# A change to a kernel

A Trainium2 kernel in raw Bass. Each change is traced through the code before it is run; then its result is given, and at the end why.

## The inputs

From the reference program:

~~~python
kernel_name = 'mk_adj_seq_d1_adj_r2_4a3624'
_drawn_inputs = setup_inputs
def setup_inputs(seed: int=0):
    np.random.seed(seed)
    _w = jnp.asarray
    def _rec_inputs():
        import jax
        import jax.numpy as jnp
        _gk = jax.random.key(seed)
        x = -0.0005207 + 1.001 * jax.random.normal(jax.random.fold_in(_gk, 1), (4096, 256), jnp.float32)
        _a = jax.random.bernoulli(jax.random.fold_in(_gk, 2), 0.00195312, (4096, 4096))
        _a = jnp.logical_or(_a, jnp.swapaxes(_a, -1, -2))
        _a = jnp.logical_or(_a, jnp.eye(4096, dtype=bool))
        adj = _a.astype(jnp.int32)
        return (x, adj)
    x, adj = _rec_inputs()
    def _L0_gnn_setup():
        import jax, jax.numpy as jnp
        import numpy as np
        N, DIM = (2048, 256)
        F_OUT = DIM // 8
        HID = int(DIM * 2.0)
        ALPHA = 0.2
        MASK_VAL = -9000000000000000.0
        def _layernorm(x, g, b, eps=1e-05):
            mu = x.mean(-1, keepdims=True)
            var = ((x - mu) ** 2).mean(-1, keepdims=True)
            return (x - mu) * jax.lax.rsqrt(var + eps) * g + b
        key = jax.random.key(seed)
        ks = jax.random.split(key, 8)
        x = jax.random.normal(ks[0], (N, DIM), jnp.float32)
        adj = jax.random.randint(ks[1], (N, N), 0, 2, jnp.int32)
        W = jax.random.normal(ks[2], (DIM, F_OUT), jnp.float32) * 0.1
        a = jax.random.normal(ks[3], (2 * F_OUT, 1), jnp.float32) * 0.1
        fc_w = jax.random.normal(ks[4], (DIM, F_OUT), jnp.float32) * 0.1
        fc_b = jnp.zeros((DIM,), jnp.float32)
        ln1_g = jnp.ones((DIM,), jnp.float32)
        ln1_b = jnp.zeros((DIM,), jnp.float32)
        ln2_g = jnp.ones((DIM,), jnp.float32)
        ln2_b = jnp.zeros((DIM,), jnp.float32)
        fc1_w = jax.random.normal(ks[5], (HID, DIM), jnp.float32) * 0.05
        fc1_b = jnp.zeros((HID,), jnp.float32)
        fc2_w = jax.random.normal(ks[6], (DIM, HID), jnp.float32) * 0.05
        fc2_b = jnp.zeros((DIM,), jnp.float32)
        return dict(x=x, adj=adj, W=W, a=a, fc_w=fc_w, fc_b=fc_b, ln1_g=ln1_g, ln1_b=ln1_b, ln2_g=ln2_g, ln2_b=ln2_b, fc1_w=fc1_w, fc1_b=fc1_b, fc2_w=fc2_w, fc2_b=fc2_b)
    _L0_gnn_all = _L0_gnn_setup()
    _L0_gnn_in = {k: v for k, v in _L0_gnn_all.items() if k in ('W', 'a', 'fc_w', 'fc_b', 'ln1_g', 'ln1_b', 'ln2_g', 'ln2_b', 'fc1_w', 'fc1_b', 'fc2_w', 'fc2_b')}
    del _L0_gnn_all
    return {'x': x, 'adj': adj, 'L0_gnn_W': _L0_gnn_in['W'], 'L0_gnn_a': _L0_gnn_in['a'], 'L0_gnn_fc_w': _L0_gnn_in['fc_w'], 'L0_gnn_fc_b': _L0_gnn_in['fc_b'], 'L0_gnn_ln1_g': _L0_gnn_in['ln1_g'], 'L0_gnn_ln1_b': _L0_gnn_in['ln1_b'], 'L0_gnn_ln2_g': _L0_gnn_in['ln2_g'], 'L0_gnn_ln2_b': _L0_gnn_in['ln2_b'], 'L0_gnn_fc1_w': _L0_gnn_in['fc1_w'], 'L0_gnn_fc1_b': _L0_gnn_in['fc1_b'], 'L0_gnn_fc2_w': _L0_gnn_in['fc2_w'], 'L0_gnn_fc2_b': _L0_gnn_in['fc2_b']}
def setup_inputs(seed=0):
    import zlib
    import numpy as np
    out = dict(_drawn_inputs(seed))
    spreads = {'L0_gnn_fc_b': (0.0, 0.1),
     'L0_gnn_ln1_g': (1.0, 0.2),
     'L0_gnn_ln1_b': (0.0, 0.1),
     'L0_gnn_ln2_g': (1.0, 0.2),
     'L0_gnn_ln2_b': (0.0, 0.1),
     'L0_gnn_fc1_b': (0.0, 0.1),
     'L0_gnn_fc2_b': (0.0, 0.1)}
    factors = {}
    for name, (base, spread) in spreads.items():
        noise = np.random.default_rng([zlib.crc32(name.encode()), seed]).standard_normal(out[name].shape)
        drawn = base * np.exp(spread * noise) if base else spread * noise
        out[name] = jnp.asarray(drawn.astype(out[name].dtype))
    for name, factor in factors.items():
        out[name] = (out[name] * factor).astype(out[name].dtype)
    return out
~~~

## The kernel

This version passes the check below. Parts that the changes do not touch are left out, as marked.

~~~python
from contextlib import ExitStack, contextmanager
import concourse.bass as bass
from concourse import mybir
ALU = mybir.AluOpType
ACT = mybir.ActivationFunctionType
AX = mybir.AxisListType
BF16 = mybir.dt.bfloat16
F32 = mybir.dt.float32
I32 = mybir.dt.int32
P = 128
N = 4096
DIM = 256
KT = DIM // P
F = 32
FE = F + 1
HID = 512
HT = HID // P
T = N // P
GT = 4
GR = GT * P
G = T // GT
UB = 4
U = T // UB
RING = 4
PARTS = 3
VC = PARTS * FE
EPS = 1e-5
ALPHA = 0.2
RSQRT_MAGIC = 0x5F3759DF
NEWTON = 3
MAX_SPREAD = 60.0
MASKED = -9e15
UNBOUND = 3e38
TB = 4
BY_SCALAR = (1, 2, 4, 5, 7)
LN1_G, LN1_B, LN2_G, LN2_B, FC1_B = 0, 2, 4, 6, 8
PARAMS = 12
def at_least(engine, semaphore, value):
    if not isinstance(value, int) or value > 0:
        engine.wait_ge(semaphore, value)
def build(nc, x, adj_t, adj_rows, w, w_t, a2, fc_wt, fc1_wt, fc2_wt, fc2_b, params, out):
    with ExitStack() as ctx:
        def sb(name, shape, dtype):
            return ctx.enter_context(nc.sbuf_tensor(name, shape, dtype))
        def sem(name):
            return ctx.enter_context(nc.semaphore(name))
        bank = [ctx.enter_context(nc.psum_tensor(f"bank{i}", [P, 512], F32)) for i in range(8)]
        acc = [bank[0:2], bank[2:4]]
        post = bank[4:8]
        ident = sb("ident", [P, P], F32)
        ones = sb("ones", [P, P], F32)
        par = sb("par", [P, PARAMS], F32)
        w_ext = sb("w_ext", [P, KT, F + 2], F32)
        wt_sb = sb("wt_sb", [F, DIM], F32)
        a2_sb = sb("a2_sb", [F, 2], F32)
        fc_sb = sb("fc_sb", [FE, DIM], F32)
        fc1_sb = sb("fc1_sb", [P, KT, HID], F32)
        fc2_sb = sb("fc2_sb", [P, HT, DIM], F32)
        fc2b_sb = sb("fc2b_sb", [P, DIM], F32)
        x_sb = sb("x_sb", [P, T, DIM], F32)
        srow = sb("srow", [P, N], F32)
        wh = sb("wh", [P, T, FE], F32)
        sd = sb("sd", [P, 2, T], F32)
        neg_d = sb("neg_d", [P, T], F32)
        bd = sb("bd", [P, 2, T], F32)
        ac = sb("ac", [P, T, 2], F32)
        val = sb("val", [P, T, 3 * VC], BF16)
        wh_sum = sb("wh_sum", [P, FE], F32)
        stats = sb("stats", [P, T, 6], F32)
        mv = sb("mv", [P, T, 2], F32)
        rstd = sb("rstd", [P, T], F32)
# ... lines 72 to 74 left out
        ti = sb("ti", [P, T], I32)
        adj = sb("adj", [P, RING, UB * GR], I32)
        non = sb("non", [P, RING, UB, GR], BF16)
        pos = sb("pos", [P, RING, UB, GR], BF16)
        every = sb("every", [P, RING, UB, GR], BF16)
        xn = sb("xn", [P, GT, DIM], F32)
        mlp = sb("mlp", [P, GT, DIM], F32)
        x_t = sb("x_t", [P, KT, GR], F32)
        hid = sb("hid", [P, HT, GR], F32)
        red = sb("red", [P, GT, 2, FE], F32)
        scl = sb("scl", [P, GT, 2, FE], F32)
# ... lines 86 to 88 left out
        res = sb("res", [P, GT, DIM], F32)
        hp_t = sb("hp_t", [FE, GR], F32)
        empty = sb("empty", [P, GT], F32)
        rden = sb("rden", [P, GT], F32)
        dg = sb("dg", [P, GT, P], F32)
        sm = sb("sm", [P, 2], F32)
        gmx = sb("gmx", [P, 2], F32)
        nb = sb("nb", [P, 2], F32)
        uu = sb("uu", [P, 3, T], F32)
        wide = sb("wide", [P, 1], I32)
        row_adj = adj[:].rearrange("p (s a) n -> p s (a n)", s=2)
        score = pos[:].rearrange("p r b i -> p (r b i)").bitcast(F32)
        limit = non[:].rearrange("p r b i -> p (r b i)").bitcast(F32)
        score_t = every[:].rearrange("p r b i -> p (r b i)").bitcast(F32)
        neg_max = sb("neg_max", [P, 2], F32)
        wsum = sb("wsum", [P, FE], F32)
        ln_rows = (xn, x1)
        ln_t = (x_t[:], res[:].rearrange("p a b -> p (a b)").rearrange("p (k i) -> p k i", k=KT))
        diag = (dg[:], mlp[:].rearrange("p a b -> p (a b)")[:, 0:GR].rearrange("p (u i) -> p u i", u=GT))
        prod = hid[:, 0:3, :].rearrange("p a b -> p (a b)")[:, 0:T * FE].rearrange("p (t c) -> p t c", c=FE)
        prod2 = sb("prod2", [P, T, FE], F32)
        s_x = [sem(f"x_landed{i}") for i in range(G)]
        s_w = sem("weights_landed")
        s_w2 = sem("mlp_weights_landed")
        s_const = sem("constants_ready")
        s_stats = sem("stats_ready")
        s_step = sem("vector_step")
        s_wa = sem("w_a_done")
        s_wext = sem("w_ext_ready")
        s_rstd = sem("rstd_ready")
        s_xn1 = sem("ln1_rows_ready")
        s_xt1 = sem("ln1_transposed")
        s_xt1c = sem("ln1_transposed_copied")
        s_wh = sem("wh_done")
        s_whc = sem("wh_copied")
        s_dg = sem("diagonals_ready")
        s_srow = sem("source_row_done")
        s_srowc = sem("source_row_copied")
        s_mx = sem("maxima_ready")
        s_mxb = sem("maxima_spread")
        s_nb = sem("guard_ready")
        s_arg = sem("row_arguments_ready")
        s_exp = sem("exponentials_ready")
        s_left = sem("rest_to_split_ready")
        s_part = sem("parts_ready")
        s_minus = sem("minus_parts_ready")
        s_wsum = sem("tile_sum_ready")
        s_whsum = sem("node_sum_done")
# ... lines 137 to 178 left out
        def part(i, q):
            base = 2 * VC * i + FE * q
            return val[:, :, base:base + FE]
        n_scalar = len(BY_SCALAR)
        n_vector = U - n_scalar
        def everies(g, k):
            if k < 0:
                g, k = g - 1, k + U
            by_scalar = sum(u <= k for u in BY_SCALAR)
            return n_vector * g + (k + 1 - by_scalar), n_scalar * g + by_scalar
        @contextmanager
        def exact_pass(engine):
            engine.wait_ge(s_wide, 1)
            is_wide = engine.value_load(wide[0:1, 0:1], min_val=0, max_val=1)
            with engine.If(is_wide == 1):
                engine.wait_ge(s_wrote, 16 * G)
                yield
            with engine.Else():
                engine.wait_ge(s_wide, 1)
        block = ctx.enter_context(nc.Block())
        @block.sync
        def _(sp):
            for c in range(G):
                sp.dma_start(x_sb[:, GT * c:GT * c + GT, :], x_v[:, GT * c:GT * c + GT, :]).then_inc(s_x[c], 16)
            def load(g, k):
                at_least(sp, s_non, U * g + k + 1 - RING)
                sp.dma_start(adj[:, k % RING, :], adj_t[g, k]).then_inc(s_adj[k % RING], 16)
            def store(p):
                sp.wait_ge(s_out, 2 * p + 2)
                sp.dma_start(out_v[:, bass.ts(p, GT), :], res[:]).then_inc(s_wrote, 16)
            for g in range(3):
                for k in range(U):
# ... lines 211 to 220 left out
            with exact_pass(sp):
                with sp.Fori(0, G) as q:
                    p = q + G
                    for u in range(GT):
                        sp.wait_ge(s_eread, GT * q + u + 1)
                        sp.dma_start(row_adj[:, u % 2, :], adj_rows[q, u]).then_inc(s_erow[u % 2], 16)
                    sp.wait_ge(s_out, 2 * p + 2)
                    sp.dma_start(out_v[:, bass.ts(q, GT), :], res[:]).then_inc(s_wrote, 16)
                sp.wait_ge(s_wrote, 16 * 2 * G)
        @block.gpsimd
        def _(pool):
            nc.gpsimd.memset(ident[:], 0.0).then_inc(s_const, 1)
            nc.gpsimd.memset(ones[:], 1.0).then_inc(s_const, 1)
            nc.gpsimd.memset(wh[:, :, F:FE], 1.0).then_inc(s_const, 1)
            nc.gpsimd.memset(hp[:], 0.0).then_inc(s_const, 1)
            pool.wait_ge(s_const, 4)
            nc.gpsimd.affine_select(out=ident[:], in_=ident[:], compare_op=ALU.not_equal, fill=1.0, base=0,
                                    pattern=[[-1, P]], channel_multiplier=1).then_inc(s_const, 1)
            pool.wait_ge(s_const, 5)
            def diagonals(c):
                pool.wait_ge(s_whc, 2 * c + 2)
                at_least(pool, s_srow, c - 1)
                nc.gpsimd.tensor_tensor(
                    diag[c % 2], ident[:].unsqueeze(1).to_broadcast([P, GT, P]),
                    sd[:, 0, bass.ts(c, GT)].unsqueeze(2).to_broadcast([P, GT, P]), ALU.mult).then_inc(s_dg, 1)
            for c in range(G):
                diagonals(c)
            def normalise(p):
                pool.wait_ge(s_ln2, p + 1)
                at_least(pool, s_xt, KT * p)
                nc.gpsimd.tensor_tensor(xn[:], x1[:], mv2[:, :, 0:1].to_broadcast([P, GT, DIM]),
                                        ALU.subtract).then_inc(s_cen, 1)
                pool.wait_ge(s_cen, p + 1)
                nc.gpsimd.tensor_tensor(xn[:], xn[:], rstd2[:].unsqueeze(2).to_broadcast([P, GT, DIM]),
                                        ALU.mult).then_inc(s_xn, 1)
            def add_bias(p):
                at_least(pool, s_wrote, 16 * p)
                nc.gpsimd.tensor_tensor(res[:], x1[:], fc2b_sb[:].unsqueeze(1).to_broadcast([P, GT, DIM]),
                                        ALU.add).then_inc(s_bias, 1)
            def add_mlp(p):
                pool.wait_ge(s_bias, p + 1)
                for h in range(2):
                    pool.wait_ge(s_mlpc, 2 * p + h + 1)
                    half = res[:, 2 * h:2 * h + 2, :]
                    nc.gpsimd.tensor_tensor(half, half, mlp[:, 2 * h:2 * h + 2, :], ALU.add).then_inc(s_out, 1)
            pool.wait_ge(s_w2, 16 * 4)
            normalise(0)
            add_bias(0)
            with pool.Fori(1, G) as p:
                normalise(p)
                add_mlp(p - 1)
                add_bias(p)
            add_mlp(G - 1)
            with exact_pass(pool):
                with pool.Fori(G, 2 * G) as p:
                    normalise(p)
                    add_bias(p)
                    add_mlp(p)
        @block.scalar
        def _(act):
            act.dma_start(par[:], params).then_inc(s_w, 16)
            act.dma_start(wt_sb[:], w_t).then_inc(s_w, 16)
            act.dma_start(a2_sb[:], a2).then_inc(s_w, 16)
            act.dma_start(w_ext[:, :, 0:F], w.rearrange("(k p) f -> p k f", p=P)).then_inc(s_w, 16)
            act.dma_start(fc_sb[:], fc_wt).then_inc(s_w2, 16)
            act.dma_start(fc1_sb[:], fc1_wt.rearrange("(k p) m -> p k m", p=P)).then_inc(s_w2, 16)
# ... lines 287 to 289 left out
            act.wait_ge(s_w, 64)
            nc.scalar.activation(w_ext[:, :, F:F + 2], post[0][:, 0:2 * KT].rearrange("p (k c) -> p k c", k=KT),
                                 ACT.Copy).then_inc(s_wext, 1)
            def mask(g, k):
                n = U * g + k
                act.wait_ge(s_adj[k % RING], 16 * ((U // RING) * g + k // RING + 1))
                at_least(act, s_pos, n + 1 - RING)
                at_least(act, s_every_v, everies(g, k - RING)[0])
                nc.scalar.activation(non[:, k % RING, :, :], adj[:, k % RING, :].rearrange("p (b i) -> p b i", b=UB),
                                     ACT.Relu, bias=1.0, scale=-1.0).then_inc(s_non, 1)
                if k in BY_SCALAR:
                    act.wait_ge(s_non, n + 1)
                    at_least(act, s_mm, n + 1 - RING)
                    nc.scalar.activation(every[:, k % RING, :, :], non[:, k % RING, :, :], ACT.Relu,
                                         bias=1.0, scale=-1.0).then_inc(s_every_s, 1)
            def ln1_copy(c):
                at_least(act, s_wh, c - 1)
                for k in range(KT):
                    act.wait_ge(s_xt1, KT * c + k + 1)
                    nc.scalar.activation(ln_t[c % 2][:, k, :], bank[2 * (c % 2) + k][:], ACT.Identity,
                                         bias=par[:, LN1_B + k:LN1_B + k + 1],
                                         scale=par[:, LN1_G + k:LN1_G + k + 1]).then_inc(s_xt1c, 1)
            def source_copy(c):
                act.wait_ge(s_srow, c + 1)
                nc.scalar.activation(srow[:, bass.ts(c, GR)], post[2 + c % 2][:], ACT.Copy).then_inc(s_srowc, 1)
            for c in range(G):
                ln1_copy(c)
                if c > 1:
                    source_copy(c - 2)
                if c >= G - RING:
                    mask(0, c - (G - RING))
            source_copy(G - 2)
            source_copy(G - 1)
            act.wait_ge(s_nb, 1)
            nc.scalar.activation(bd[:, 0, :], sd[:, 1, :], ACT.Exp, bias=nb[:, 0:1]).then_inc(s_exp, 1)
            nc.scalar.activation(bd[:, 1, :], sd[:, 1, :], ACT.Exp, bias=nb[:, 1:2], scale=ALPHA).then_inc(s_exp, 1)
            act.wait_ge(s_arg, 1)
            nc.scalar.activation(ac[:, :, 0], uu[:, 0, :], ACT.Exp).then_inc(s_exp, 1)
            nc.scalar.activation(ac[:, :, 1], uu[:, 1, :], ACT.Exp).then_inc(s_exp, 1)
            for q in range(PARTS):
                for i in range(2):
                    act.wait_ge(s_left, 2 * q + i + 1)
                    nc.scalar.activation(part(i, q), (prod, prod2[:])[i], ACT.Copy).then_inc(s_part, 1)
            def hp_copy(p):
                act.wait_ge(s_hpt, p + 1)
                at_least(act, s_fc, 2 * p)
                nc.scalar.activation(hp_t[:], post[0][0:FE, :], ACT.Copy).then_inc(s_hptc, 1)
            def ln2_copy(p, k):
                act.wait_ge(s_xt, KT * p + k + 1)
                nc.scalar.activation(x_t[:, k, :], post[k][:], ACT.Identity,
                                     bias=par[:, LN2_B + k:LN2_B + k + 1],
                                     scale=par[:, LN2_G + k:LN2_G + k + 1]).then_inc(s_xtc, 1)
            def gelu(p, m):
                act.wait_ge(s_fc1, HT * p + m + 1)
                nc.scalar.activation(hid[:, m, :], post[2 + m % 2][:], ACT.Gelu,
                                     bias=par[:, FC1_B + m:FC1_B + m + 1]).then_inc(s_gelu, 1)
            def mlp_copy(p, h):
                act.wait_ge(s_fc2, 2 * p + h + 1)
                act.wait_ge(s_bias, p + 1)
                nc.scalar.activation(mlp[:, 2 * h:2 * h + 2, :], post[2 + h][:].rearrange("p (t d) -> p t d", d=DIM),
                                     ACT.Copy).then_inc(s_mlpc, 1)
            act.wait_ge(s_part, 2 * PARTS)
            def group(g, one, two):
# ... lines 353 to 373 left out
            with exact_pass(act):
                with act.Fori(0, G) as q:
                    for u in range(GT):
# ... lines 377 to 379 left out
                        for b in range(T // TB):
                            act.wait_ge(s_etr, T // TB * n + b + 1)
                            nc.scalar.activation(score_t[:, TB * P * b:TB * P * (b + 1)], acc[1][b % 2][:],
                                                 ACT.Copy).then_inc(s_etrc, 1)
                    p = q + G
                    hp_copy(p)
                    for k in range(KT):
                        ln2_copy(p, k)
                    for m in range(HT):
# ... lines 389 to 392 left out
        def _(dve):
            class_count = [0]
            def step(ins):
                class_count[0] += 1
                ins.then_inc(s_step, 1)
                dve.wait_ge(s_step, class_count[0])
            def rsqrt(link, var, y, a, i):
                v = nt_v = a[1]
                link(nc.vector.tensor_scalar(v, var, EPS, None, ALU.add))
                link(nc.vector.tensor_scalar(i, v.bitcast(I32), 1, None, ALU.logical_shift_right))
                link(nc.vector.tensor_scalar(y.bitcast(I32), i, -1.0, float(RSQRT_MAGIC), ALU.mult, ALU.add))
                for _ in range(NEWTON):
                    link(nc.vector.tensor_tensor(a[0], y, y, ALU.mult))
                    link(nc.vector.scalar_tensor_tensor(a[0], a[0], -0.5, v, ALU.mult, ALU.mult))
                    link(nc.vector.scalar_tensor_tensor(y, a[0], 1.5, y, ALU.add, ALU.mult))
            def ln1_statistics(h):
                for c in range(G // 2 * h, G // 2 * (h + 1)):
                    dve.wait_ge(s_x[c], 16)
                    for t in range(GT * c, GT * c + GT):
                        ins = nc.vector.bn_stats(stats[:, t, :], x_sb[:, t, :])
                step(ins)
                half = slice(T // 2 * h, T // 2 * (h + 1))
                for t in range(T // 2 * h, T // 2 * (h + 1)):
                    ins = nc.vector.bn_aggr(mv[:, t, :], stats[:, t, :])
                step(ins)
                rsqrt(step, mv[:, half, 1], rstd[:, half], (nt[:, 0, half], nt[:, 1, half]), ti[:, half])
            def ln1_rows(c):
                at_least(dve, s_xt1, KT * (c - 1))
                for u in range(GT):
                    t = GT * c + u
                    ins = nc.vector.tensor_scalar(ln_rows[c % 2][:, u, :], x_sb[:, t, :], mv[:, t, 0:1], rstd[:, t:t + 1],
                                                  ALU.subtract, ALU.mult)
                ins.then_inc(s_xn1, 1)
            def wh_copy(c):
                dve.wait_ge(s_wh, c + 1)
                if c == 0:
                    dve.wait_ge(s_const, 5)
                got = post[c % 2][:, 0:GT * (F + 2)].rearrange("p (t f) -> p t f", t=GT)
                nc.vector.tensor_copy(wh[:, GT * c:GT * c + GT, 0:F], got[:, :, 0:F]).then_inc(s_whc, 1)
                nc.vector.tensor_copy(sd[:, :, GT * c:GT * c + GT].rearrange("p s t -> p t s"),
                                      got[:, :, F:F + 2]).then_inc(s_whc, 1)
            def masks(g, k):
                n = U * g + k
                dve.wait_ge(s_non, n + 1)
                at_least(dve, s_mm, n + 1 - RING)
                for b in range(UB):
                    j = UB * k + b
                    ins = nc.vector.scalar_tensor_tensor(pos[:, k % RING, b, :], srow[:, bass.ts(g, GR)],
                                                         neg_d[:, j:j + 1], non[:, k % RING, b, :],
                                                         ALU.is_ge, ALU.is_gt)
                ins.then_inc(s_pos, 1)
                if k not in BY_SCALAR:
                    nc.vector.tensor_scalar(every[:, k % RING, :, :], non[:, k % RING, :, :], 0.0, None,
                                            ALU.is_equal).then_inc(s_every_v, 1)
            ln1_statistics(0)
            ln1_rows(0)
            ln1_rows(1)
            ln1_statistics(1)
            for c in range(2, G):
                wh_copy(c - 2)
                ln1_rows(c)
            wh_copy(G - 2)
            wh_copy(G - 1)
            dve.wait_ge(s_whc, 2 * G)
            step(nc.vector.tensor_scalar(neg_d[:], sd[:, 1, :], -1.0, None, ALU.mult))
            nc.vector.tensor_reduce(sm[:, 0:1], sd[:, 1, :], AX.X, ALU.max)
            step(nc.vector.tensor_reduce(sm[:, 1:2], neg_d[:], AX.X, ALU.max))
            dve.wait_ge(s_srow, G - 1)
            for i in range(2):
                ins = nc.vector.tensor_scalar(dg[:, i, :], ident[:], sm[:, i:i + 1], None, ALU.mult)
            ins.then_inc(s_mx, 1)
            dve.wait_ge(s_srowc, 1)
            masks(0, 0)
            masks(0, 1)
            dve.wait_ge(s_mxb, 1)
            step(nc.vector.tensor_reduce(gmx[:], post[0][:, 0:2 * P].rearrange("p (a b) -> p a b", a=2), AX.X, ALU.max))
            nc.vector.tensor_scalar(nb[:, 0:1], gmx[:, 0:1], -1.0, None, ALU.mult)
            nc.vector.tensor_scalar(nb[:, 1:2], gmx[:, 0:1], -ALPHA, None, ALU.mult).then_inc(s_nb, 1)
            step(nc.vector.tensor_tensor(sm[:, 0:1], gmx[:, 0:1], gmx[:, 1:2], ALU.add))
            nc.vector.tensor_scalar(wide[:], sm[:, 0:1], MAX_SPREAD, None, ALU.is_gt).then_inc(s_wide, 1)
            step(nc.vector.tensor_scalar(uu[:, 2, :], sd[:, 0, :], gmx[:, 0:1], None, ALU.add))
            step(nc.vector.scalar_tensor_tensor(nt[:, 0, :], uu[:, 2, :], ALPHA, uu[:, 2, :], ALU.mult, ALU.max))
            nc.vector.tensor_tensor(uu[:, 0, :], uu[:, 2, :], nt[:, 0, :], ALU.subtract)
            nc.vector.scalar_tensor_tensor(uu[:, 1, :], uu[:, 2, :], ALPHA, nt[:, 0, :], ALU.mult,
                                           ALU.subtract).then_inc(s_arg, 1)
            dve.wait_ge(s_exp, 2)
            left = (prod, prod2[:])
            for i in range(2):
                nc.vector.tensor_tensor(left[i], wh[:], bd[:, i, :].unsqueeze(2).to_broadcast([P, T, FE]),
                                        ALU.mult).then_inc(s_left, 1)
            for q in range(PARTS - 1):
                for i in range(2):
# ... lines 485 to 489 left out
            nc.vector.tensor_scalar(val[:, :, VC:2 * VC], val[:, :, 2 * VC:3 * VC], -1.0, None,
                                    ALU.mult).then_inc(s_minus, 1)
            step(nc.vector.tensor_reduce(wsum[:], wh[:].rearrange("p t c -> p c t"), AX.X, ALU.add))
            nc.vector.tensor_copy(wsum[:, 0:1], wsum[:, 0:1]).then_inc(s_wsum, 1)
            dve.wait_ge(s_exp, 4)
            dve.wait_ge(s_srowc, G)
            COMBINE = 7
            def combine(p, par_):
                count = [0]
                def link(ins):
                    count[0] += 1
                    ins.then_inc(s_cstep, 1)
                    dve.wait_ge(s_cstep, COMBINE * p + count[0])
# ... lines 503 to 520 left out
                nc.vector.tensor_tensor(hp[:, :, 0:FE], num[:], rden[:].unsqueeze(2).to_broadcast([P, GT, FE]),
                                        ALU.mult).then_inc(s_hp, 1)
                dve.wait_ge(s_hp, p + 1)
                link(nc.vector.tensor_copy(empty[:, 0:1], rden[:, 0:1]))
# ... lines 525 to 529 left out
                def link(ins):
                    count[0] += 1
                    ins.then_inc(s_lstep, 1)
                    dve.wait_ge(s_lstep, LN2 * p + count[0])
# ... lines 534 to 551 left out
            def group(g, parity, first):
                for k in range(3 if first else 0, U):
                    masks(g, k)
                    if not first:
                        if k == 1:
                            combine(g - 1, 1 - parity)
                        if k == 4:
                            residual(g - 1)
            group(0, 0, True)
            dve.wait_ge(s_whsum, 1)
            nc.vector.tensor_copy(wh_sum[:], post[1][:, 0:FE]).then_inc(s_whsumc, 1)
            dve.wait_ge(s_whsumc, 1)
            group(1, 1, False)
# ... lines 565 to 569 left out
            STEPS = 7
            with exact_pass(dve):
                with dve.Fori(0, G) as c:
                    nc.vector.tensor_tensor(dg[:], ident[:].unsqueeze(1).to_broadcast([P, GT, P]),
                                            sd[:, 1, bass.ts(c, GT)].unsqueeze(2).to_broadcast([P, GT, P]),
                                            ALU.mult).then_inc(s_ediag, 1)
                    dve.wait_ge(s_edst, c + 1)
                    nc.vector.tensor_copy(srow[:, bass.ts(c, GR)], bank[1][:]).then_inc(s_edstc, 1)
                dve.wait_ge(s_edstc, G)
                nc.vector.tensor_copy(neg_max[:, 0:1], gmx[:, 0:1]).then_inc(s_eread, 2)
                dve.wait_ge(s_eread, 2)
                with dve.Fori(0, G) as q:
                    p = q + G
                    for u in range(GT):
                        n = GT * q + u
                        dve.wait_ge(s_efree, n + 1)
                        nc.vector.tensor_tensor(score, srow[:], sd[:, 0, bass.ds(n, 1)].to_broadcast([P, N]),
                                                ALU.add).then_inc(s_estep, 1)
                        dve.wait_ge(s_estep, STEPS * n + 1)
                        nc.vector.scalar_tensor_tensor(score, score, ALPHA, score, ALU.mult,
                                                       ALU.max).then_inc(s_estep, 1)
                        dve.wait_ge(s_estep, STEPS * n + 2)
                        dve.wait_ge(s_erow[u % 2], 16 * (GT // 2 * q + u // 2 + 1))
                        nc.vector.tensor_scalar(limit, row_adj[:, u % 2, :], 0.0, UNBOUND, ALU.is_gt,
                                                ALU.mult).then_inc(s_eread, 1)
                        dve.wait_ge(s_eread, n + 3)
                        nc.vector.scalar_tensor_tensor(score, limit, MASKED, score, ALU.add,
# ... lines 597 to 600 left out
                        nc.vector.tensor_scalar(neg_max[:, 1:2], neg_max[:, 0:1], -1.0, None,
                                                ALU.mult).then_inc(s_emax, 1)
                        dve.wait_ge(s_esum, n + 1)
                        nc.vector.tensor_copy(red[:, 0, 0, :], bank[0][:, 0:FE]).then_inc(s_estep, 1)
# ... lines 605 to 609 left out
                        nc.vector.tensor_scalar(hp[:, u, 0:FE], red[:, 0, 0, :], rden[:, 0:1], None,
                                                ALU.mult).then_inc(s_estep, 1)
                        dve.wait_ge(s_estep, STEPS * n + 7)
                    nc.vector.tensor_copy(empty[:, 0:1], rden[:, 0:1]).then_inc(s_hp, 1)
                    residual(p, q)
        @block.tensor
        def _(pe):
            pe.wait_ge(s_w, 64)
            for k in range(KT):
                ins = nc.tensor.matmul(post[0][:, 2 * k:2 * k + 2], wt_sb[:, P * k:P * k + P], a2_sb[:],
                                       start=True, stop=True)
            ins.then_inc(s_wa, 1)
            pe.wait_ge(s_const, 5)
            def ln1_transpose(c):
                pe.wait_ge(s_xn1, c + 1)
                at_least(pe, s_xt1c, KT * (c - 1))
                for k in range(KT):
                    for u in range(GT):
                        ins = nc.tensor.transpose(bank[2 * (c % 2) + k][:, P * u:P * u + P],
                                                  ln_rows[c % 2][:, u, P * k:P * k + P], ident[:])
                    ins.then_inc(s_xt1, 1)
            def project(c):
                pe.wait_ge(s_xt1c, KT * c + KT)
                at_least(pe, s_whc, 2 * (c - 1))
                for u in range(GT):
                    for k in range(KT):
                        ins = nc.tensor.matmul(post[c % 2][:, (F + 2) * u:(F + 2) * (u + 1)],
                                               ln_t[c % 2][:, k, P * u:P * u + P],
                                               w_ext[:, k, :], start=(k == 0), stop=(k == KT - 1))
                ins.then_inc(s_wh, 1)
            def source_row(c):
                pe.wait_ge(s_dg, c + 1)
                at_least(pe, s_srowc, c - 1)
                nc.tensor.matmul(post[2 + c % 2][:], ones[:], diag[c % 2].rearrange("p u i -> p (u i)"), start=True,
                                 stop=True).then_inc(s_srow, 1)
            ln1_transpose(0)
            pe.wait_ge(s_wext, 1)
            for c in range(G):
                if c + 1 < G:
                    ln1_transpose(c + 1)
                project(c)
                if c > 0:
                    source_row(c - 1)
            source_row(G - 1)
            pe.wait_ge(s_mx, 1)
            nc.tensor.matmul(post[0][:, 0:2 * P], ones[:], dg[:, 0:2, :].rearrange("p u i -> p (u i)"), start=True,
                             stop=True).then_inc(s_mxb, 1)
            pe.wait_ge(s_part, 2 * PARTS)
            pe.wait_ge(s_minus, 1)
            def unit(g, k, parity):
                by_vector, by_scalar = everies(g, k)
                pe.wait_ge(s_pos, U * g + k + 1)
                if k in BY_SCALAR:
                    pe.wait_ge(s_every_s, by_scalar)
                else:
                    pe.wait_ge(s_every_v, by_vector)
                if k == 0:
                    at_least(pe, s_comb, 2 * (g - 1))
                for b in range(UB):
                    j = UB * k + b
                    for u in range(GT):
                        to, col = acc[parity][u // 2], 2 * VC * (u % 2)
                        nc.tensor.matmul(to[:, col:col + 2 * VC], pos[:, k % RING, b, P * u:P * u + P],
                                         val[:, j, 0:2 * VC], start=(j == 0 and u % 2 == 0), stop=False,
                                         skip_group_check=True)
                        ins = nc.tensor.matmul(to[:, col + VC:col + 2 * VC], every[:, k % RING, b, P * u:P * u + P],
                                               val[:, j, 2 * VC:3 * VC], start=False, stop=(j == T - 1),
                                               skip_group_check=True)
                ins.then_inc(s_mm, 1)
            def hp_transpose(p):
                pe.wait_ge(s_hp, p + 1)
                at_least(pe, s_xtc, KT * p)
                for u in range(GT):
                    ins = nc.tensor.transpose(post[0][:, P * u:P * u + P], hp[:, u, :], ident[:])
                ins.then_inc(s_hpt, 1)
            def fc(p):
                pe.wait_ge(s_hptc, p + 1)
                for u in range(GT):
                    ins = nc.tensor.matmul(post[u // 2][:, DIM * (u % 2):DIM * (u % 2 + 1)],
                                           hp_t[:, P * u:P * u + P], fc_sb[:], start=True, stop=True)
                    if u % 2:
                        ins.then_inc(s_fc, 1)
            def ln2_transpose(p):
                pe.wait_ge(s_xn, p + 1)
                for k in range(KT):
                    for u in range(GT):
                        ins = nc.tensor.transpose(post[k][:, P * u:P * u + P], xn[:, u, P * k:P * k + P], ident[:])
                    ins.then_inc(s_xt, 1)
            def fc1(p, m):
                pe.wait_ge(s_xtc, KT * p + KT)
                if m < 2:
                    at_least(pe, s_mlpc, 2 * p - 1 + m)
                else:
                    pe.wait_ge(s_gelu, HT * p + m - 1)
                for k in range(KT):
                    ins = nc.tensor.matmul(post[2 + m % 2][:], fc1_sb[:, k, P * m:P * m + P], x_t[:, k, :],
                                           start=(k == 0), stop=(k == KT - 1))
                ins.then_inc(s_fc1, 1)
            def fc2(p, u):
                pe.wait_ge(s_gelu, HT * p + HT)
                for m in range(HT):
                    ins = nc.tensor.matmul(post[2 + u // 2][:, DIM * (u % 2):DIM * (u % 2 + 1)],
                                           hid[:, m, P * u:P * u + P], fc2_sb[:, m, :], start=(m == 0),
                                           stop=(m == HT - 1))
                if u % 2:
                    ins.then_inc(s_fc2, 1)
# ... lines 716 to 735 left out
            pe.wait_ge(s_wsum, 1)
            nc.tensor.matmul(post[1][:, 0:FE], ones[:], wsum[:], start=True, stop=True).then_inc(s_whsum, 1)
            pe.wait_ge(s_w2, 64)
            group(1, 1, 0, None)
# ... lines 740 to 744 left out
            with exact_pass(pe):
                with pe.Fori(0, G) as c:
                    pe.wait_ge(s_ediag, c + 1)
                    nc.tensor.matmul(bank[1][:], ones[:], dg[:].rearrange("p u i -> p (u i)"), start=True,
                                     stop=True).then_inc(s_edst, 1)
                nc.tensor.transpose(bank[0][:, 0:P], ident[:], ident[:]).then_inc(s_efree, 1)
                with pe.Fori(0, G) as q:
                    p = q + G
                    for u in range(GT):
# ... lines 754 to 766 left out
                        ins.then_inc(s_esum, 1)
                        nc.tensor.transpose(bank[1][:, 0:P], ident[:], ident[:]).then_inc(s_efree, 1)
                    hp_transpose(p)
                    fc(p)
# ... lines 771 to 775 left out
def kernel(x, adj, L0_gnn_W, L0_gnn_a, L0_gnn_fc_w, L0_gnn_fc_b, L0_gnn_ln1_g, L0_gnn_ln1_b, L0_gnn_ln2_g,
# ... lines 777 to 781 left out
    def columns(v):
        return np.asarray(v).reshape(-1, P).T
# ... lines 784 to 800 left out
    aps = [nc.dram_tensor(k, v.shape, dts[v.dtype.name], kind="ExternalInput").ap() for k, v in arrays.items()]
    out = nc.dram_tensor("out", (N, DIM), F32, kind="ExternalOutput").ap()
# ... lines 803 to 806 left out
~~~

## The check

Each version is built for the chip and then run in the instruction-level simulator with its race detector on. The run must end, and the outputs must be finite and agree with the reference within bounds. A version can fail by a data race, a semaphore race, a deadlock, NaN or inf, wrong values, a read of memory that it has not written, or a refusal by the build. The simulator fills memory that was never written with NaN and refuses most reads of bytes that still belong to an earlier tile. The race detector takes semaphore waits and drains, with what follows from them, as order. Queue order serves between TensorE's matmuls and transposes, except in the row-tile case below; on another engine it does not order a compute instruction's write after an earlier compute instruction's read, whatever the distance. It also counts as data races, when nothing orders them, two engines on one PSUM bank and 32-partition quadrant, reads included; two matmuls from different row tiles of one tiling mode into one bank and quadrant; and two Pool instructions in which different Q7 cores both read or both write the same 16 partitions, the cores being counted from each operand's start partition. A wait on an engine's compute instruction covers its earlier compute instructions. Most reads of SBUF or PSUM bytes last written under another tensor's name are refused, padding included.

## Change 1, to the kernel above

~~~diff
--- before.py
+++ after.py
@@ -31,6 +31,7 @@
 MAX_SPREAD = 60.0
 MASKED = -9e15
 UNBOUND = 3e38
+CONSTANTS = 7
 TB = 4
 BY_SCALAR = (1, 2, 4, 5, 7)
 LN1_G, LN1_B, LN2_G, LN2_B, FC1_B = 0, 2, 4, 6, 8
@@ -51,6 +52,7 @@
         ones = sb("ones", [P, P], F32)
         par = sb("par", [P, PARAMS], F32)
         w_ext = sb("w_ext", [P, KT, F + 2], F32)
+        pick = sb("pick", [F + 2, P], F32)
         wt_sb = sb("wt_sb", [F, DIM], F32)
         a2_sb = sb("a2_sb", [F, 2], F32)
         fc_sb = sb("fc_sb", [FE, DIM], F32)
@@ -104,7 +106,7 @@
         wsum = sb("wsum", [P, FE], F32)
         ln_rows = (xn, x1)
         ln_t = (x_t[:], res[:].rearrange("p a b -> p (a b)").rearrange("p (k i) -> p k i", k=KT))
-        diag = (dg[:], mlp[:].rearrange("p a b -> p (a b)")[:, 0:GR].rearrange("p (u i) -> p u i", u=GT))
+        wh_t = hid[0:F + 2, 2:4, :]
         prod = hid[:, 0:3, :].rearrange("p a b -> p (a b)")[:, 0:T * FE].rearrange("p (t c) -> p t c", c=FE)
         prod2 = sb("prod2", [P, T, FE], F32)
         s_x = [sem(f"x_landed{i}") for i in range(G)]
@@ -120,8 +122,9 @@
         s_xt1 = sem("ln1_transposed")
         s_xt1c = sem("ln1_transposed_copied")
         s_wh = sem("wh_done")
+        s_whtc = sem("wh_transposed_copied")
+        s_whp = sem("wh_projected")
         s_whc = sem("wh_copied")
-        s_dg = sem("diagonals_ready")
         s_srow = sem("source_row_done")
         s_srowc = sem("source_row_copied")
         s_mx = sem("maxima_ready")
@@ -233,18 +236,12 @@
             nc.gpsimd.memset(ones[:], 1.0).then_inc(s_const, 1)
             nc.gpsimd.memset(wh[:, :, F:FE], 1.0).then_inc(s_const, 1)
             nc.gpsimd.memset(hp[:], 0.0).then_inc(s_const, 1)
-            pool.wait_ge(s_const, 4)
+            nc.gpsimd.memset(pick[:], 0.0).then_inc(s_const, 1)
+            pool.wait_ge(s_const, 5)
+            nc.gpsimd.memset(pick[F:F + 1, :], 1.0).then_inc(s_const, 1)
+            pool.wait_ge(s_const, 6)
             nc.gpsimd.affine_select(out=ident[:], in_=ident[:], compare_op=ALU.not_equal, fill=1.0, base=0,
                                     pattern=[[-1, P]], channel_multiplier=1).then_inc(s_const, 1)
-            pool.wait_ge(s_const, 5)
-            def diagonals(c):
-                pool.wait_ge(s_whc, 2 * c + 2)
-                at_least(pool, s_srow, c - 1)
-                nc.gpsimd.tensor_tensor(
-                    diag[c % 2], ident[:].unsqueeze(1).to_broadcast([P, GT, P]),
-                    sd[:, 0, bass.ts(c, GT)].unsqueeze(2).to_broadcast([P, GT, P]), ALU.mult).then_inc(s_dg, 1)
-            for c in range(G):
-                diagonals(c)
             def normalise(p):
                 pool.wait_ge(s_ln2, p + 1)
                 at_least(pool, s_xt, KT * p)
@@ -303,21 +300,29 @@
                     nc.scalar.activation(every[:, k % RING, :, :], non[:, k % RING, :, :], ACT.Relu,
                                          bias=1.0, scale=-1.0).then_inc(s_every_s, 1)
             def ln1_copy(c):
-                at_least(act, s_wh, c - 1)
+                at_least(act, s_whp, c - 1)
                 for k in range(KT):
                     act.wait_ge(s_xt1, KT * c + k + 1)
                     nc.scalar.activation(ln_t[c % 2][:, k, :], bank[2 * (c % 2) + k][:], ACT.Identity,
                                          bias=par[:, LN1_B + k:LN1_B + k + 1],
                                          scale=par[:, LN1_G + k:LN1_G + k + 1]).then_inc(s_xt1c, 1)
+            def projection_copy(c):
+                act.wait_ge(s_whp, c + 1)
+                at_least(act, s_wh, c - 1)
+                at_least(act, s_srow, c - 1)
+                nc.scalar.activation(wh_t[:, c % 2, :], post[c % 2][0:F + 2, :], ACT.Copy).then_inc(s_whtc, 1)
             def source_copy(c):
                 act.wait_ge(s_srow, c + 1)
-                nc.scalar.activation(srow[:, bass.ts(c, GR)], post[2 + c % 2][:], ACT.Copy).then_inc(s_srowc, 1)
+                nc.scalar.activation(srow[:, bass.ts(c, GR)], post[3][:], ACT.Copy).then_inc(s_srowc, 1)
             for c in range(G):
                 ln1_copy(c)
+                if c > 0:
+                    projection_copy(c - 1)
                 if c > 1:
                     source_copy(c - 2)
                 if c >= G - RING:
                     mask(0, c - (G - RING))
+            projection_copy(G - 1)
             source_copy(G - 2)
             source_copy(G - 1)
             act.wait_ge(s_nb, 1)
@@ -405,12 +410,13 @@
                     link(nc.vector.tensor_tensor(a[0], y, y, ALU.mult))
                     link(nc.vector.scalar_tensor_tensor(a[0], a[0], -0.5, v, ALU.mult, ALU.mult))
                     link(nc.vector.scalar_tensor_tensor(y, a[0], 1.5, y, ALU.add, ALU.mult))
+            def ln1_sums(c):
+                dve.wait_ge(s_x[c], 16)
+                for t in range(GT * c, GT * c + GT):
+                    ins = nc.vector.bn_stats(stats[:, t, :], x_sb[:, t, :])
+                ins.then_inc(s_stats, 1)
             def ln1_statistics(h):
-                for c in range(G // 2 * h, G // 2 * (h + 1)):
-                    dve.wait_ge(s_x[c], 16)
-                    for t in range(GT * c, GT * c + GT):
-                        ins = nc.vector.bn_stats(stats[:, t, :], x_sb[:, t, :])
-                step(ins)
+                dve.wait_ge(s_stats, G // 2 * (h + 1))
                 half = slice(T // 2 * h, T // 2 * (h + 1))
                 for t in range(T // 2 * h, T // 2 * (h + 1)):
                     ins = nc.vector.bn_aggr(mv[:, t, :], stats[:, t, :])
@@ -426,8 +432,8 @@
             def wh_copy(c):
                 dve.wait_ge(s_wh, c + 1)
                 if c == 0:
-                    dve.wait_ge(s_const, 5)
-                got = post[c % 2][:, 0:GT * (F + 2)].rearrange("p (t f) -> p t f", t=GT)
+                    dve.wait_ge(s_const, CONSTANTS)
+                got = post[2][:, 0:GT * (F + 2)].rearrange("p (t f) -> p t f", t=GT)
                 nc.vector.tensor_copy(wh[:, GT * c:GT * c + GT, 0:F], got[:, :, 0:F]).then_inc(s_whc, 1)
                 nc.vector.tensor_copy(sd[:, :, GT * c:GT * c + GT].rearrange("p s t -> p t s"),
                                       got[:, :, F:F + 2]).then_inc(s_whc, 1)
@@ -444,20 +450,24 @@
                 if k not in BY_SCALAR:
                     nc.vector.tensor_scalar(every[:, k % RING, :, :], non[:, k % RING, :, :], 0.0, None,
                                             ALU.is_equal).then_inc(s_every_v, 1)
+            for c in range(G // 2):
+                ln1_sums(c)
             ln1_statistics(0)
-            ln1_rows(0)
-            ln1_rows(1)
+            for c in range(G // 2):
+                ln1_rows(c)
+                ln1_sums(G // 2 + c)
             ln1_statistics(1)
-            for c in range(2, G):
-                wh_copy(c - 2)
+            for c in range(G // 2, G):
                 ln1_rows(c)
+                wh_copy(c - G // 2)
+            for c in range(G // 2, G - 2):
+                wh_copy(c)
             wh_copy(G - 2)
             wh_copy(G - 1)
             dve.wait_ge(s_whc, 2 * G)
             step(nc.vector.tensor_scalar(neg_d[:], sd[:, 1, :], -1.0, None, ALU.mult))
             nc.vector.tensor_reduce(sm[:, 0:1], sd[:, 1, :], AX.X, ALU.max)
             step(nc.vector.tensor_reduce(sm[:, 1:2], neg_d[:], AX.X, ALU.max))
-            dve.wait_ge(s_srow, G - 1)
             for i in range(2):
                 ins = nc.vector.tensor_scalar(dg[:, i, :], ident[:], sm[:, i:i + 1], None, ALU.mult)
             ins.then_inc(s_mx, 1)
@@ -619,7 +629,7 @@
                 ins = nc.tensor.matmul(post[0][:, 2 * k:2 * k + 2], wt_sb[:, P * k:P * k + P], a2_sb[:],
                                        start=True, stop=True)
             ins.then_inc(s_wa, 1)
-            pe.wait_ge(s_const, 5)
+            pe.wait_ge(s_const, CONSTANTS)
             def ln1_transpose(c):
                 pe.wait_ge(s_xn1, c + 1)
                 at_least(pe, s_xt1c, KT * (c - 1))
@@ -630,18 +640,20 @@
                     ins.then_inc(s_xt1, 1)
             def project(c):
                 pe.wait_ge(s_xt1c, KT * c + KT)
-                at_least(pe, s_whc, 2 * (c - 1))
+                at_least(pe, s_whtc, c - 1)
+                for k in range(KT):
+                    ins = nc.tensor.matmul(post[c % 2][0:F + 2, :], w_ext[:, k, :], ln_t[c % 2][:, k, :],
+                                           start=(k == 0), stop=(k == KT - 1))
+                ins.then_inc(s_whp, 1)
+            def turn(c):
+                pe.wait_ge(s_whtc, c + 1)
+                at_least(pe, s_whc, 2 * c)
                 for u in range(GT):
-                    for k in range(KT):
-                        ins = nc.tensor.matmul(post[c % 2][:, (F + 2) * u:(F + 2) * (u + 1)],
-                                               ln_t[c % 2][:, k, P * u:P * u + P],
-                                               w_ext[:, k, :], start=(k == 0), stop=(k == KT - 1))
+                    ins = nc.tensor.transpose(post[2][:, (F + 2) * u:(F + 2) * (u + 1)],
+                                              wh_t[:, c % 2, P * u:P * u + P], ident[0:F + 2, 0:F + 2])
                 ins.then_inc(s_wh, 1)
-            def source_row(c):
-                pe.wait_ge(s_dg, c + 1)
-                at_least(pe, s_srowc, c - 1)
-                nc.tensor.matmul(post[2 + c % 2][:], ones[:], diag[c % 2].rearrange("p u i -> p (u i)"), start=True,
-                                 stop=True).then_inc(s_srow, 1)
+                at_least(pe, s_srowc, c)
+                nc.tensor.matmul(post[3][:], pick[:], wh_t[:, c % 2, :], start=True, stop=True).then_inc(s_srow, 1)
             ln1_transpose(0)
             pe.wait_ge(s_wext, 1)
             for c in range(G):
@@ -649,8 +661,8 @@
                     ln1_transpose(c + 1)
                 project(c)
                 if c > 0:
-                    source_row(c - 1)
-            source_row(G - 1)
+                    turn(c - 1)
+            turn(G - 1)
             pe.wait_ge(s_mx, 1)
             nc.tensor.matmul(post[0][:, 0:2 * P], ones[:], dg[:, 0:2, :].rearrange("p u i -> p (u i)"), start=True,
                              stop=True).then_inc(s_mxb, 1)
~~~

### Trace

**Step 1. Hunks in diff order.**
- Constant `CONSTANTS = 7`; new SBUF tensor `pick` [34, 128] fp32.
- `diag` goes; `wh_t = hid[0:34, 2:4, :]` comes.
- `s_whtc` and `s_whp` are added, `s_dg` goes.
- Pool: two memsets of `pick`, waits 5 and 6, `diagonals` removed.
- ACT: `ln1_copy` waits on `s_whp`; new `projection_copy`; `source_copy` always reads `post[3]`.
- DVE: `ln1_sums` with `s_stats`; `wh_copy` reads `post[2]`; new prologue order; the `s_srow` wait before `dg` goes.
- PE: `project` gives [34, 512] in `post[c % 2]`; `turn` transposes into `post[2]` and makes the source row in `post[3]`.

**Step 2. Does `pick` fit?** Bytes per partition. From `ident` to `fc2b_sb`: 512+512+48+272+1024+8+1024+4096+4096+1024 = 12616. `x_sb` 32768 and `srow` 16384 give 61768. `wh` 4224, `sd` 256, `neg_d` 128, `bd` 256, `ac` 256, `val` 19008, `wh_sum` 132, `stats` 768, `mv` 256, `rstd` 128, `ti` 128 give 87308. `adj` 32768 and three masks of 16384 give 169228. `xn`, `mlp`, `x_t`, `res` at 4096, `hid` 8192, `red` and `scl` 1056 each give 195916. `hp_t` 2048, `empty` and `rden` 32, `dg` 2048, the small ones 420, `wsum` 132, `prod2` 4224 give 204820. Six tensors are declared out of view (`nt`, `mv2`, `rstd2`, `num`, `hp`, `x1`); their uses suggest about 256+32+16+528+2048+4096 = 6976, so about 211796. With 512 more it is 212308, and the Trainium skill puts usable space at about 208 KiB = 212992. The margin is thin, roughly 680 bytes; rounding small tensors to 32 bytes costs about 300. It fits by this estimate.

**Step 3. Are the constants counted right?** Increments: `ident`, `ones`, `wh`, `hp`, `pick` make 5; `pick[F:F + 1, :]` makes 6; `affine_select` makes 7. The second memset starts at partition 32, where a different Q7 core serves the same partition than in the full memset, but `pool.wait_ge(s_const, 5)` separates them. PE waits 7 before using `ident` or `pick`; DVE waits 7 in `wh_copy(0)`, before its reads of `ident` in the `dg` build and its writes to `hp` and `wh`.

**Step 4. Are the new matmul operands legal and the values right?** `project`: stationary `w_ext[:, k, :]` [128, 34], moving [128, 512], output 34 partitions × 512 fp32, exactly one bank, accumulated over k=0,1 with `start=(k == 0)`. Row f of the output is feature f for the 512 nodes. The zero region is quadrants 0 and 1 of that bank, which no other group holds open.
`turn`: in [34, 128], identity [34, 34], out [128, 34] at columns 0, 34, 68, 102; fp32 on both sides. `got` reads columns 0 to 135, all written. Node 128u+p lands on partition p, slot u, as before.
The source matmul: K=34, `pick` selects row 32, which is column F of `w_ext`, formerly `sd[:, 0, :]`. Zeros multiply finite rows. All three start at partition 0, so no second row tile position arises.

**Step 5. Is `wh_t` written before it is read, and not overwritten too soon?** `projection_copy(c)` waits `s_whp` c+1, then `s_wh` c-1 and `s_srow` c-1. For c=2: both reads of slot 0 by `turn(0)` are complete. For c=7: `s_wh` ≥ 6 and `s_srow` ≥ 6, so `turn(5)` is finished. `turn(c)` waits `s_whtc` c+1. The name is `hid` in both write and read.

**Step 6. Do PSUM banks collide?** `post[0]`/`post[1]`: `project(2)` waits `s_whtc` 1, the copy of chunk 0; `project(7)` waits 6, the copy of 5. The early w·a result in `post[0]` is read before `s_wext`, which PE waits on.
`post[2]`: `turn(c)` waits `s_whc` 2c, so both DVE copies of chunk c-1 are done.
`post[3]`: waits `s_srowc` c, so `source_copy(c-1)` is done; always using one bank is covered.
The maxima matmul writes `post[0]` after `turn(7)` waited `s_whtc` 8, so the last ACT reads are closed.

**Step 7. Does `ln_t` survive?** `ln1_copy(c)` waits `s_whp` c-1, meaning `project(0..c-2)` have read their slot. At c=2 the value is 1; at c=7 it is 6. Only `project` reads `ln_t`, so `s_whp` is the proper count.

**Step 8. Can the DVE order be stale or racy?** Sums 0–3 bring `s_stats` to 4 and `ln1_statistics(0)` waits 4. Then rows 0, sums 4, up to rows 3, sums 7: 8, the second wait. Rows 0–3 use t=0..15, exactly the first half's `mv` and `rstd`. Statistics for the second half write disjoint halves. `ln1_rows(2)` waits `s_xt1` 2, transpose 0 done with `xn`; `ln1_rows(3)` waits 4, transpose 1. Whether the hidden part of `residual` also uses `s_stats` is not visible; no printed line does.

**Step 9. Is there a cycle?** PE trip c: transpose c+1, project c, turn c-1. Trip 0 needs rows 0 and 1. Trip 1: transpose 2, project 1, `turn(0)` needs `projection_copy(0)`, which ACT issues after `ln1_copy(1)`; nothing from `wh_copy`. Trip 2: `turn(1)` needs `wh_copy(0)`. DVE reaches it after rows 4, which needs transpose 2 from trip 1: available. `wh_copy(0)` needs `turn(0)`, trip 1.
Middle: rows 6 needs transpose 4 (trip 3), `wh_copy(2)` needs `turn(2)` (trip 3), itself needing `wh_copy(1)`, already queued earlier. Rows 7 needs transpose 5 (trip 4); `wh_copy(3)` needs `turn(3)` (trip 4).
Last: trip 7 `turn(6)` needs `projection_copy(6)`, `wh_copy(5)`, `source_copy(5)`; the two ACT copies are in ACT trip 7 and rest on `project(6)` and `turn(5)`. `turn(7)` needs `projection_copy(7)`, `wh_copy(6)` and `source_copy(6)`, which rests on `turn(6)`.
ACT's masks in trips 4–7 wait only for the adjacency DMA and ACT's own `s_non`. No cycle.

**Step 10. What went with the removed waits?** DVE's `s_srow` wait protected `dg` from PE's diagonal reads; `dg` now has no earlier user. Pool's waits in `diagonals` protected `dg` and `mlp`; Pool writes neither now. Pool's later writes to `xn` and `res` must follow PE's reads of them in transpose 6 and project 7: `normalise(0)` waits `s_ln2` 1, set by DVE in the residual work, after `dve.wait_ge(s_mxb, 1)`, and that matmul follows both on PE.
`prod` covers 1056 words, so it overlaps the first 32 words of slot 0 of `wh_t`. DVE writes it after the same `s_mxb` wait, which follows all `turn` calls. `srow` chunk 0 is still guarded by `s_srowc` 1 and the rest by `dve.wait_ge(s_srowc, G)`.

**Step 11. Weighing.** No fault was found. The riskiest new access is the reuse of `hid` rows 2–3 for `wh_t`, closed in the loop by `at_least(act, s_wh, c - 1)` with `at_least(act, s_srow, c - 1)`, and against `prod` by `dve.wait_ge(s_mxb, 1)`. What remains open is the narrow SBUF margin and any unseen use of `s_stats`. The forecast is a pass.

Verdict before the run: it passes the check (chance of passing: 87 in 100).

### Result

The version passed the check.

## Why change 1 passed

A near version failed with a data race:

~~~text
RaceCondition: Serialization hazard (Pool instruction with Q7 core 0 writing SBUF partitions 32-47 then Pool instruction with Q7 core 2 writing SBUF partitions 32-47): the earlier instruction is Pool instruction #10 and engine Pool is only synchronized with Pool instructions through #9 when the current instruction issues; two Q7 cores both reading, or both writing, the same 16 SBUF partitions at the same time can corrupt data and hang the Pool engine (seen on trn2 hardware). Make the Pool engine wait for the earlier instruction's completion before it issues the current one.
Earlier instruction:
[cut]
~~~

From that version to this one:

~~~diff
--- before.py
+++ after.py
@@ -240,4 +240,5 @@
             pool.wait_ge(s_const, 5)
             nc.gpsimd.memset(pick[F:F + 1, :], 1.0).then_inc(s_const, 1)
+            pool.wait_ge(s_const, 6)
             nc.gpsimd.affine_select(out=ident[:], in_=ident[:], compare_op=ALU.not_equal, fill=1.0, base=0,
                                     pattern=[[-1, P]], channel_multiplier=1).then_inc(s_const, 1)
~~~

The easiest place to break is the one Pool instruction that starts off partition 0: `nc.gpsimd.memset(pick[F:F + 1, :], 1.0)`, with F = 32. Cores are counted from the operand's start partition, so core 0 writes there. The next instruction, `affine_select` on all 128 partitions of `ident`, has core 2 writing partitions 32-47. The buffers differ; the rule concerns two cores on the same 16 partitions. `pool.wait_ge(s_const, 6)` orders that pair, and `pool.wait_ge(s_const, 5)` orders the memset against the five memsets before it, which start at partition 0.

The near version differs only by lacking the wait for 6. Its message has core 0, then core 2, writing partitions 32-47, with Pool synchronized only through #9 and the earlier instruction #10. These are the one-row memset, the only Pool instruction printed that starts at partition 32, and `affine_select`, the next one; the wait for 5 covers the five memsets before. The rule comes from the message and the stated check. The Trainium skill adds that consecutive Pool instructions are no barrier between Q7 cores.

Before the change, the memsets of `ident`, `ones`, `wh` and (its shape is unprinted) likely `hp` started at partition 0, and `pool.wait_ge(s_const, 4)` stood before `affine_select`.

Much of the rest holds through `s_whtc`, `s_whp`, `s_wh`, `s_whc`, `s_srow` and `s_srowc`, whose counts protect `ln_t`, `wh_t` and the banks `post[0]` to `post[3]` in the loop.

On a chip. No chip run of this version is shown, and a pass in the simulator leaves that open.

The trace in hindsight. Step 3 came nearest the deciding place: it saw that the memset at partition 32 is served by another core and closed the pair with the earlier memset through `pool.wait_ge(s_const, 5)`. It left the pair with `affine_select` untested, though step 1 lists the wait for 6; that is the pair the near version broke. Steps 5 to 9 recount correctly and close the reuse of `wh_t` and the banks. Step 2 guessed the sizes of six undeclared tensors; the build's success settles the space doubt. Step 8's doubt about unseen use of `s_stats` and step 10's reliance on `s_ln2`, set in left-out lines, are settled in the simulator by the pass.

When a Pool instruction is added whose operand starts at a partition other than 0, check that a completion wait or an explicit drain separates it from every Pool instruction, before or after, wherever different cores both read or both write the same 16 partitions, even in different buffers.
